# A change to a kernel

A Trainium2 kernel in raw Bass. Each change is traced through the code before it is run; then its result is given, and at the end why.

## The inputs

From the reference program:

~~~python
kernel_name = 'mk_decoder_postln_d1_seqx_r8_1e11f3'
~~~

The reference program's inputs, by name, type and shape:

~~~text
x: float32 [32, 64, 256]
ctx_512: float32 [32, 64, 64]
L0_attn_memory: float32 [256, 128]
L0_attn_Wq: float32 [1024, 256]
L0_attn_Wk: float32 [1024, 128]
L0_attn_Wv: float32 [1024, 128]
L0_attn_Wo: float32 [256, 1024]
L0_attn_log_beta: float32 [8]
L0_attn_g_state: float32 [256]
L0_attn_b_state: float32 [256]
L0_attn_g_mem: float32 [128]
L0_attn_b_mem: float32 [128]
L0_xattn_Wq: float32 [2048, 256]
L0_xattn_w_kc_q: float32 [16, 128, 192]
L0_xattn_w_kc_kv: float32 [16, 128, 64]
L0_xattn_W_qr: float32 [16, 192, 64]
L0_xattn_W_kr: float32 [16, 64, 64]
L0_xattn_Wo: float32 [256, 2048]
L0_ffn_weight: float32 [256, 256]
L0_ffn_scale_weight: float32 [256]
L0_ffn_bias: float32 [256]
~~~

## The kernel

This version passes the check below. Parts that the changes do not touch are left out, as marked.

~~~python
from contextlib import ExitStack
import concourse.bass as bass
from concourse import mybir
P = 128
F32 = mybir.dt.float32
I32 = mybir.dt.int32
ALU = mybir.AluOpType
ACT = mybir.ActivationFunctionType
AX_X = mybir.AxisListType.X
RED_MAX = bass.bass_isa.ReduceOp.max
EPS = 1e-5
BATCH, SEQ, HID = 32, 64, 256
ROWS = BATCH * SEQ
TILES = ROWS // P
SLOTS = 4
PASSES = TILES // SLOTS
CT = HID // P
HEADS, MEM = 8, 256
NT = MEM // P
STEPS = 3
XH, XD, XQ, XR = 16, 64, 192, 64
PAIRS = XH // 2
QS = XQ // 2
N_SMALL = 9
U_MAX = 1.0 - MEM ** -0.5
QUICK = dict(evals=4, first=(0.909, 1.202, 0.152), slots=SLOTS)
GENERAL = dict(evals=8, first=(1.0, 1.0, 0.0), slots=1)
LAST_STEP = 3e-3
class Pipeline:
    def __init__(self, stages, period, slots=SLOTS):
        self.slots, self.passes = slots, TILES // slots
        self.order = []
        for j in range(slots):
            for pos, *what in stages:
                at = pos + j * period / slots
                late = at >= period
                self.order.append((at - period if late else at, not late, j, late, tuple(what)))
        self.order.sort(key=lambda r: r[:3])
        self.order = [(j, late, what) for _, _, j, late, what in self.order]
    def play(self, eng, run):
        def last_use(now, k, names):
            uses = [u for u, (_, _, what) in enumerate(self.order) if what[0] in names]
            first, last = isinstance(now, int) and now == 0, isinstance(now, int) and now == self.passes
            here = [u for u in uses if u < k and not (first and self.order[u][1]) and not (last and not self.order[u][1])]
            if here:
                j, late, what = self.order[here[-1]]
                return (now - 1 if late else now), j, what
            if first:
                return None
            j, late, what = self.order[uses[-1]]
            assert not late
            return now - 1, j, what
        def stage(now, k):
            j, late, what = self.order[k]
            run(now - 1 if late else now, lambda *names: last_use(now, k, names), j, what)
        for k, (_, late, _) in enumerate(self.order):
            if not late:
                stage(0, k)
        with eng.Fori(1, self.passes) as now:
            for k in range(len(self.order)):
                stage(now, k)
        for k, (_, late, _) in enumerate(self.order):
            if late:
                stage(self.passes, k)
def memory_pipeline(evals, slots):
    step_len = 4 * evals + 4
    one = [(0, "norm_in", 0, 0), (0.3, "turn_in", 0, 0)]
    for s in range(STEPS):
        first = 4 + s * step_len
        last = first + 4 * (evals - 1)
        one += [(first - 3.6, "scores", s, 0), (first - 1.6, "row_max", s, 0)]
        for e in range(evals):
            b = first + 4 * e
            one += [(b, "resid_lo", s, e), (b + 0.1, "resid_hi", s, e), (b + 0.3, "moments", s, e),
                    (b + 1.35, "sums", s, e), (b + 1.4, "root", s, e), (b + 1.45, "inverse", s, e),
                    (b + 1.5, "newton", s, e), (b + 2.2, "clip", s, e)]
        one += [(last + 2.3, "weights", s, 0), (last + 2.6, "turn_weights", s, 0), (last + 3.9, "square_weights", s, 0)]
    one += [(last + 3.9 + 0.1, "project", 0, 0), (last + 7.0, "norm_out", 0, 0)]
    return Pipeline(one, 8 + STEPS * step_len, slots)
def latent_pipeline():
    names = ["fetch", "turn_x", "queries", "scores", "shift", "exp", "sum", "normalise", "turn_probs", "contexts",
             "project", "residual"]
    return Pipeline([(k, n) for k, n in enumerate(names)], len(names))
def dense_pipeline():
    return Pipeline([(0, "norm_in"), (1, "turn"), (2.6, "dense"), (3.3, "residual")], 4)
def prep_jobs():
    jobs = [("wk_t", i) for i in range(2)] + [("wv_t", i) for i in range(2)] + [("mem_t", 0)]
    jobs += [("k_t", i) for i in range(4)] + [("v_t", i) for i in range(4)]
    jobs += [("wo_t", i) for i in range(4)]
    jobs += [("wqr_t", i) for i in range(6)] + [("wkr_t", i) for i in range(2)]
    jobs += [("g", i) for i in range(4)]
    jobs += [("xwo_t", i) for i in range(8)]
    for i in range(4):
        jobs += [("j", 4 * i + k) for k in range(4)] + [("a", i)]
    jobs += [("b", i) for i in range(4)] + [("ffn_t", 0)]
    jobs += [("score_in", h) for h in range(HEADS)]
    jobs += [("score_step", h) for h in range(HEADS)]
    jobs += [("value_out", h) for h in range(HEADS)]
    return jobs
def decoder_kernel(nc, x, ctx_kv, memory, Wq, Wk, Wv, Wo, log_beta, g_state, b_state, g_mem, b_mem,
                   xWq, w_kc_q, w_kc_kv, W_qr, W_kr, xWo, ffn_w, ffn_scale, ffn_bias,
                   rope_cos, rope_sin, out):
    jobs = prep_jobs()
    job_no = {job: n for n, job in enumerate(jobs)}
    with ExitStack() as ctx:
        def sb(name, shape, dt=F32):
            return ctx.enter_context(nc.sbuf_tensor(name, shape, dt))
        def sem(name):
            return ctx.enter_context(nc.semaphore(name))
        def per_slot(name):
            return [sem(f"{name}{j}") for j in range(SLOTS)]
        rows = sb("rows", [P, TILES * HID])
        weights_s = sb("weights_s", [P, 3 * HEADS * 2 * HID])
        latent_q_w = sb("latent_q_w", [P, CT, XH * XD])
        latent_o_w = sb("latent_o_w", [P, PAIRS, HID])
        ffn_wt = sb("ffn_wt", [P, CT, HID])
        ident = sb("ident", [P, P])
        bias_rows = sb("bias_rows", [P, HID])
        beta = sb("beta", [P, HEADS])
        g_col, b_col = sb("g_col", [P, CT]), sb("b_col", [P, CT])
        gm_col, bm_col = sb("gm_col", [P, 1]), sb("bm_col", [P, 1])
        ffn_s = sb("ffn_s", [P, CT])
        cos_sb, sin_sb = sb("cos_sb", [P, 2, XD]), sb("sin_sb", [P, 2, XD])
        stats = sb("stats", [P, SLOTS, 6])
        mem_stats, mem_mv = sb("mem_stats", [P, NT, 6]), sb("mem_mv", [P, NT, 2])
        mem_var, mem_std, mem_rstd = (sb(n, [P, NT]) for n in ("mem_var", "mem_std", "mem_rstd"))
        tile_stats = sb("tile_stats", [P, TILES, 6])
        tile_mv = sb("tile_mv", [P, TILES, 2])
        tile_var, tile_std, tile_rstd = (sb(n, [P, TILES]) for n in ("tile_var", "tile_std", "tile_rstd"))
        small = {n: sb(n, [P, SLOTS, HEADS]) for n in
                 ("neg_max", "one_less_max", "resid_sum", "sum_mean", "sq_sum", "sq_root", "inv_sum", "gap", "delta",
                  "first_delta", "neg_u", "neg_u_raw")}
        moments = sb("moments", [P, SLOTS, HEADS, 3])
        step2, step4, unsettled = (sb(n, [P, SLOTS, HEADS]) for n in ("step2", "step4", "unsettled"))
        worst, worst_all = sb("worst", [P, 1]), sb("worst_all", [P, 1])
        too_far = sb("too_far", [P, 1])
        flag = sb("flag", [P, 1], I32)
        neg_u_start, first_scale = sb("neg_u_start", [P, 2, HEADS]), sb("first_scale", [P, 2, HEADS])
        tile_mv_flat = tile_mv[:, :, :].rearrange("p t k -> p (t k)")
        tile_stats_flat = tile_stats[:, :, :].rearrange("p t k -> p (t k)")
        work = sb("work", [P, 27648])
        def carve(region, at, *dims):
            n = 1
            for d in dims:
                n *= d
            view = region[:, at:at + n]
            if len(dims) == 1:
                return view
            names = "abcd"[:len(dims)]
            return view.rearrange(f"p ({' '.join(names)}) -> p {' '.join(names)}",
                                  **{k: d for k, d in zip(names[1:], dims[1:])})
        score_in_w = carve(weights_s, 0, HEADS, CT, MEM)
        score_step_w = carve(weights_s, 4096, HEADS, NT, MEM)
        value_out_w = carve(weights_s, 8192, HEADS, NT, HID)
        xwo_raw = carve(weights_s, 0, CT, XH * P)
# ... lines 156 to 201 left out
        banks = ctx.enter_context(nc.psum_tensor("banks", [P, 8, 512], F32))
        def pbank(b, n, *dims):
            view = banks[:, b:b + n, :].rearrange("p b n -> p (b n)")
            if not dims:
                return view
            names = "abc"[:len(dims)]
            return view.rearrange(f"p ({' '.join(names)}) -> p {' '.join(names)}",
                                  **{k: d for k, d in zip(names[1:], dims[1:])})
# ... lines 210 to 229 left out
        def slot_sems(scope, name, slots=SLOTS):
            return [scope.enter_context(nc.semaphore(f"{name}{j}")) for j in range(slots)]
        def load_x(sp, done):
            sp.dma_start(rows[:, :].rearrange("p (t c) -> p t c", c=HID),
                         x.rearrange("(t p) c -> p t c", p=P)).then_inc(done, 16)
        def x_stats(dve, loaded):
            dve.wait_ge(loaded, 16)
            for t in range(TILES):
                ins = nc.vector.bn_stats(tile_stats[:, t, :], rows[:, HID * t:HID * (t + 1)])
            ins.then_inc(x_stats_ready, 1)
        def row_norms(dve, n, step, var_ready, std_ready):
            for t in range(TILES):
                ins = nc.vector.bn_aggr(tile_mv[:, t, :], tile_stats[:, t, :])
            ins.then_inc(step, 1)
            dve.wait_ge(step, 2 * n + 1)
            nc.vector.tensor_scalar(tile_var[:, :], tile_mv[:, :, 1], EPS, None, ALU.add).then_inc(var_ready, 1)
            dve.wait_ge(std_ready, n + 1)
            nc.vector.reciprocal(tile_rstd[:, :], tile_std[:, :]).then_inc(step, 1)
            dve.wait_ge(step, 2 * n + 2)
        def row_roots(act, n, var_ready, std_ready):
            act.wait_ge(var_ready, n + 1)
            nc.scalar.activation(tile_std[:, :], tile_var[:, :], ACT.Sqrt).then_inc(std_ready, 1)
        def at_tile(tile):
            if isinstance(tile, int):
                return (rows[:, tile * HID:(tile + 1) * HID], tile_mv[:, tile, 0:1], tile_rstd[:, tile:tile + 1])
            return (rows[:, bass.ds(tile * HID, HID)], tile_mv_flat[:, bass.ds(tile * 2, 1)],
                    tile_rstd[:, bass.ds(tile, 1)])
        def store_row(pool, summed, stored_, tile, total, j):
            pool.wait_ge(summed[j], total + 1)
            if isinstance(tile, int):
                dst, st = rows[:, tile * HID:(tile + 1) * HID], tile_stats[:, tile, :]
            else:
                dst, st = rows[:, bass.ds(tile * HID, HID)], tile_stats_flat[:, bass.ds(tile * 6, 6)]
            nc.gpsimd.tensor_copy(dst, y_row[:, j, :]).then_inc(stored_[j], 1)
            nc.gpsimd.tensor_copy(st, stats[:, j, :]).then_inc(stored_[j], 1)
        with nc.Block() as block:
# ... lines 266 to 288 left out
            def _(pool):
                nc.gpsimd.memset(kckv_pad, 0.0).then_inc(pad_ready, 1)
                pool.dma_start(beta[:, :], log_beta.rearrange("(a h) -> a h", a=1).to_broadcast([P, HEADS])).then_inc(ld_small, 16)
                for col, src in ((g_col, g_state), (b_col, b_state), (gm_col, g_mem), (bm_col, b_mem), (ffn_s, ffn_scale)):
                    pool.dma_start(col[:, :], src.rearrange("(t p) -> p t", p=P),
                                   allow_slow_non_contiguous=True).then_inc(ld_small, 16)
# ... lines 295 to 302 left out
                for n, path in enumerate((QUICK, GENERAL)):
                    nc.gpsimd.memset(neg_u_start[:, n, :], -path["first"][2]).then_inc(setup, 1)
                    nc.gpsimd.memset(first_scale[:, n, :], path["first"][0]).then_inc(setup, 1)
                for sems, n in ((row_stored, 2), (kv_read, 1)):
                    for s in sems:
# ... lines 308 to 310 left out
            def evacuate(eng, which):
                def copy(dst, src):
                    if which == 0:
                        return nc.scalar.activation(dst, src, ACT.Copy)
                    return nc.vector.tensor_copy(dst, src)
                def scaled(dst, src, col):
                    if which == 0:
                        return nc.scalar.activation(dst, src, ACT.Copy, scale=col)
                    return nc.vector.tensor_scalar(dst, src, col, None, ALU.mult)
                for n, (kind, i) in enumerate(jobs):
# ... lines 321 to 325 left out
                    if kind == "mem_t":
                        eng.wait_ge(ld_small, 16 * N_SMALL)
                        ins = nc.scalar.activation(mem_t, bank[:, 0:MEM], ACT.Identity,
                                                   scale=gm_col[:, 0:1], bias=bm_col[:, 0:1])
                    elif kind == "wk_t":
                        ins = copy(wk_t[:, 512 * i:512 * (i + 1)], bank)
# ... lines 332 to 371 left out
            def _(act):
                act.wait_ge(mem_var_ready, 1)
                nc.scalar.activation(mem_std[:, :], mem_var[:, :], ACT.Sqrt).then_inc(mem_std_ready, 1)
                act.wait_ge(ld_small, 16 * N_SMALL)
                nc.scalar.activation(beta[:, :], beta[:, :], ACT.Exp).then_inc(beta_ready, 1)
                act.wait_ge(beta_ready, 1)
                nc.scalar.activation(beta[:, :], beta[:, :], ACT.Copy, scale=0.5).then_inc(beta_ready, 1)
                evacuate(act, 0)
            @block.vector
# ... lines 381 to 400 left out
            def _(pe):
                def emptied(kind, i):
                    n = job_no[(kind, i)] + 1
                    pe.wait_ge(prep_emptied[0], (n + 1) // 2)
                    if n // 2:
                        pe.wait_ge(prep_emptied[1], n // 2)
                pe.wait_ge(setup, 2)
                for n, (kind, i) in enumerate(jobs):
# ... lines 409 to 412 left out
                    T = nc.tensor.transpose
                    def M(out, lhsT, rhs, start, stop):
                        return nc.tensor.matmul(out, lhsT, rhs, start=start, stop=stop)
# ... lines 416 to 439 left out
                        for t in range(CT):
                            ins = M(bank[:, 256 * t:256 * (t + 1)], wq_raw[:, i, P * t:P * (t + 1)], k_t[:, i, :], True, True)
                    elif kind == "score_step":
                        for t in range(NT):
                            ins = M(bank[:, 256 * t:256 * (t + 1)], v_t[:, i, P * t:P * (t + 1)], k_t[:, i, :], True, True)
                    elif kind == "value_out":
                        for t in range(NT):
                            ins = M(bank[:, 256 * t:256 * (t + 1)], v_t[:, i, P * t:P * (t + 1)], wo_t[:, i, :], True, True)
                    elif kind == "wqr_t":
                        pe.wait_ge(ld_qr, 32)
                        for q in range(4):
                            ins = T(bank[0:XR, P * q:P * (q + 1)], wqr_raw[:, 4 * i + q, :], ident[:, :])
                    elif kind == "wkr_t":
                        for q in range(4):
                            ins = T(bank[0:XR, P * q:P * (q + 1)], wkr_raw[:, 4 * i + q, :], ident[:, :])
                    elif kind == "g":
                        emptied("wkr_t", 1)
                        for q in range(4):
                            h = 4 * i + q
                            for t in range(2):
                                ins = M(bank[0:QS, P * q + XD * t:P * q + XD * (t + 1)],
                                        wqr_t[0:XR, XQ * h + QS * t:XQ * h + QS * (t + 1)],
                                        wkr_t[0:XR, XD * h:XD * (h + 1)], True, True)
                    elif kind == "xwo_t":
                        pe.wait_ge(ld_xo, 16)
                        for q in range(2):
                            h = 2 * i + q
                            for t in range(CT):
                                ins = T(bank[:, 256 * q + P * t:256 * q + P * (t + 1)],
                                        xwo_raw[:, t, P * h:P * (h + 1)], ident[:, :])
                    elif kind == "j":
                        if i >= 4:
                            emptied("a", i // 4 - 1)
                        pe.wait_ge(ld_xq, 32)
                        for t in range(2):
                            ins = M(bank[0:QS, 256 * t:256 * (t + 1)], kcq_raw[:, i, QS * t:QS * (t + 1)],
                                    xwq_raw[:, i, :], True, True)
                    elif kind == "a":
                        emptied("j", 4 * i + 3)
                        for c in range(CT):
                            for q in range(4):
                                h = 4 * i + q
                                for t in range(2):
                                    ins = M(bank[:, 256 * c + XD * q:256 * c + XD * (q + 1)],
                                            j_sb[0:QS, h % 4, 256 * t + P * c:256 * t + P * (c + 1)],
                                            g_sb[0:QS, h, t, :], t == 0, t == 1)
                    elif kind == "b":
                        pe.wait_ge(ld_pad, 32)
                        emptied("xwo_t", 7)
                        for q in range(2):
                            g = 2 * i + q
                            for odd in range(2):
                                ins = M(bank[:, 256 * q:256 * (q + 1)], kckv_pad[:, 2 * g + odd, :],
                                        xwo_t[:, 2 * g + odd, :], odd == 0, odd == 1)
                    elif kind == "ffn_t":
                        pe.wait_ge(ffn_scaled_ready, CT)
                        for c in range(CT):
                            for t in range(CT):
                                ins = T(bank[:, 256 * c + P * t:256 * c + P * (t + 1)],
                                        ffn_scaled[:, t, P * c:P * (c + 1)], ident[:, :])
                    ins.then_inc(prep_filled, 1)
        def memory_attention(block, tag, evals, first, slots, always):
            pipe = memory_pipeline(evals, slots)
            def layer_sem(name):
                layer_1_sems.append(nc.alloc_semaphore(name=f"{tag}_{name}"))
                return layer_1_sems[-1]
            def layer_sems(name):
                return [layer_sem(f"{name}{j}") for j in range(slots)]
            hat_ready, turned_in, scores_ready, offset_ready = (layer_sems(n) for n in
                ("hat_ready", "turned_in", "scores_ready", "offset_ready"))
            resid_ready, moments_ready, sum_ready, sum_mean_ready, sq_ready, inv_ready, root_ready, u_ready = (
                layer_sems(n) for n in ("resid_ready", "moments_ready", "sum_ready", "sum_mean_ready", "sq_ready",
                                        "inv_ready", "root_ready", "u_ready"))
            weights_ready, weights_turned, proj_ready = (layer_sems(n) for n in
                ("weights_ready", "weights_turned", "proj_ready"))
            scores_used = layer_sems("scores_used")
            turn_emptied = layer_sems("turn_emptied")
            max_ready, pool_step, settle_step = layer_sems("max_ready"), layer_sems("pool_step"), layer_sems("settle_step")
            if always:
                summed, stored_, step, var_ready, std_ready = row_summed, row_stored, norm_step, tile_var_ready, tile_std_ready
            else:
                summed, stored_ = layer_sems("row_summed"), layer_sems("row_stored")
                step, var_ready, std_ready = (layer_sem(n) for n in ("norm_step", "var_ready", "std_ready"))
                x_loaded = layer_sem("x_loaded")
            PER = 3
            QUARTERS = 4
            T_PASS = QUARTERS * (STEPS + 2)
            def turn_count(p, stage, s, n):
                use = {"turn_in": 0, "turn_weights": 1 + s, "project": 1 + STEPS}[stage]
                return p * T_PASS + (use * QUARTERS + n)
            def turn_free(pe, before, q):
                use = before("turn_in", "turn_weights", "project")
                if use:
                    p, j, (stage, s, _) = use
                    pe.wait_ge(turn_emptied[j], turn_count(p, stage, s, q + 1 if stage == "turn_weights" else QUARTERS))
            def pool_count(p, s, e, n):
                return p * (STEPS * (evals * PER + 1)) + (s * (evals * PER + 1) + e * PER + (1 if e else 0) + n)
            def eval_count(p, s, e):
                return p * (STEPS * evals) + (s * evals + e + 1)
            def scores_count(p, s, n):
                return p * (STEPS * HEADS) + (s * HEADS + n)
            fa, fb, _ = first
            tag_no = 0 if always else 1
            def part(engine):
                def wrap(body):
                    def run(eng):
                        if always:
                            return body(eng)
                        asked = eng.alloc_register(f"{tag}_asked")
                        eng.reg_load(asked, flag[0:1, 0:1])
                        with eng.If_ne(asked, 0):
                            body(eng)
                    return engine(run)
                return wrap
            if not always:
                @part(block.sync)
                def _(sp):
                    load_x(sp, x_loaded)
            @part(block.scalar)
            def _(act):
                row_roots(act, 0, var_ready, std_ready)
                def run(p, before, j, what):
                    stage, s, e = what
                    if stage == "turn_in":
                        act.wait_ge(turned_in[j], p + 1)
                        for t in range(CT):
                            nc.scalar.activation(x_hat_t[:, j, t, :], ps_turn_flat[:, P * t:P * (t + 1)], ACT.Identity,
                                                 scale=g_col[:, t:t + 1], bias=b_col[:, t:t + 1]).then_inc(turn_emptied[j], 2)
                    elif stage in ("resid_lo", "resid_hi"):
                        half = range(0, 4) if stage == "resid_lo" else range(4, HEADS)
                        if e == 0:
                            act.wait_ge(offset_ready[j], p * STEPS + (s + 1))
                            for h in half:
                                nc.scalar.activation(resid0[:, j, h, :], ps_scores[:, h, :], ACT.Relu,
                                                     bias=small["one_less_max"][:, j, h:h + 1]).then_inc(scores_used[j], 1)
                        else:
                            act.wait_ge(u_ready[j], p * (STEPS * evals) + (s * evals + e))
                            for h in half:
                                nc.scalar.activation(resid[:, j, h, :], resid0[:, j, h, :], ACT.Relu,
                                                     bias=small["neg_u"][:, j, h:h + 1]).then_inc(resid_ready[j], 1)
                    elif stage == "root":
                        act.wait_ge(sq_ready[j], p * (STEPS * evals) + (s * evals + e + 1))
                        nc.scalar.activation(small["sq_root"][:, j, :], small["sq_sum"][:, j, :], ACT.Sqrt,
                                             scale=(fb / fa) ** 2 if e == 0 else 1.0).then_inc(root_ready[j], 1)
                    elif stage == "square_weights":
                        for q in range(4):
                            act.wait_ge(weights_turned[j], p * (STEPS * 4) + (s * 4 + q + 1))
                            nc.scalar.activation(weights_t[:, j, 2 * q:2 * q + 2, :], ps_turn_flat[:, 512 * q:512 * (q + 1)]
                                                 .rearrange("p (h n) -> p h n", h=2), ACT.Square).then_inc(turn_emptied[j], 1)
                pipe.play(act, run)
            @part(block.vector)
            def _(dve):
                if not always:
                    x_stats(dve, x_loaded)
                    dve.wait_ge(x_stats_ready, 2)
                row_norms(dve, 0, step, var_ready, std_ready)
                def run(p, before, j, what):
                    stage, s, e = what
                    if stage == "norm_in":
                        src, mean, rstd = at_tile(p * slots + j)
                        nc.vector.tensor_scalar(x_hat[:, j, :], src, mean, rstd, ALU.subtract, ALU.mult).then_inc(hat_ready[j], 1)
                    elif stage == "row_max":
                        for q in range(4):
                            dve.wait_ge(scores_ready[j], p * (STEPS * 4) + (s * 4 + q + 1))
                            ins = nc.vector.tensor_reduce(small["neg_max"][:, j, 2 * q:2 * q + 2],
                                                          ps_scores[:, 2 * q:2 * q + 2, :], AX_X, ALU.max, negate=True)
                        ins.then_inc(max_ready[j], 1)
                        dve.wait_ge(max_ready[j], p * STEPS + (s + 1))
                        nc.vector.tensor_scalar(small["one_less_max"][:, j, :], small["neg_max"][:, j, :], 1.0, None,
                                                ALU.add).then_inc(offset_ready[j], 1)
                    elif stage == "moments":
                        for h in range(0, HEADS, 2):
                            if e == 0:
                                dve.wait_ge(scores_used[j], scores_count(p, s, h + 2))
                            else:
                                dve.wait_ge(resid_ready[j], p * (STEPS * (evals - 1) * HEADS) +
                                            ((s * (evals - 1) + e - 1) * HEADS + h + 2))
                            r = (resid if e else resid0)[:, j, h:h + 2, :]
                            ins = nc.vector.bn_stats(moments[:, j, h:h + 2, :].rearrange("p h k -> p (h k)"),
                                                     r.rearrange("p h n -> p n h"))
                        ins.then_inc(moments_ready[j], 1)
                    elif stage == "inverse":
                        dve.wait_ge(sum_ready[j], eval_count(p, s, e))
                        nc.vector.reciprocal(small["inv_sum"][:, j, :], small["resid_sum"][:, j, :]).then_inc(inv_ready[j], 1)
                    elif stage == "clip":
                        dve.wait_ge(pool_step[j], pool_count(p, s, e, PER + (e == 0)))
                        nc.vector.tensor_scalar(small["neg_u"][:, j, :], small["neg_u_raw"][:, j, :], 0.0, -U_MAX,
                                                ALU.min, ALU.max).then_inc(u_ready[j], 1)
                    elif stage == "weights":
                        dve.wait_ge(u_ready[j], p * (STEPS * evals) + (s * evals + evals))
                        for h in range(HEADS):
                            ins = nc.vector.tensor_scalar(resid[:, j, h, :], resid0[:, j, h, :],
                                                          small["neg_u"][:, j, h:h + 1], 0.0, ALU.add, ALU.max)
                            if h % 2:
                                ins.then_inc(weights_ready[j], 1)
                    elif stage == "norm_out":
                        src, _, _ = at_tile(p * slots + j)
                        dve.wait_ge(proj_ready[j], p + 1)
                        dve.wait_ge(stored_[j], p * 2 + 2)
                        nc.vector.tensor_tensor(y_row[:, j, :], ps_turn_flat[:, 0:HID], src, ALU.add).then_inc(turn_emptied[j], QUARTERS)
                        dve.wait_ge(turn_emptied[j], turn_count(p, "project", 0, QUARTERS))
                        nc.vector.bn_stats(stats[:, j, :], y_row[:, j, :]).then_inc(summed[j], 1)
                pipe.play(dve, run)
            @part(block.gpsimd)
            def _(pool):
                if not always:
                    for j in range(slots):
                        pool.sem_inc(stored_[j], 2)
                def run(p, before, j, what):
                    stage, s, e = what
                    if stage == "norm_out":
                        store_row(pool, summed, stored_, p * slots + j, p, j)
                    v = {k: t[:, j, :] for k, t in small.items()}
                    if stage == "sums":
                        pool.wait_ge(moments_ready[j], eval_count(p, s, e))
                        nc.gpsimd.tensor_tensor(v["resid_sum"], moments[:, j, :, 0], moments[:, j, :, 1],
                                                ALU.mult).then_inc(sum_ready[j], 1)
                        pool.wait_ge(sum_ready[j], eval_count(p, s, e))
                        nc.gpsimd.tensor_tensor(v["sum_mean"], v["resid_sum"], moments[:, j, :, 1],
                                                ALU.mult).then_inc(sum_mean_ready[j], 1)
                        pool.wait_ge(sum_mean_ready[j], eval_count(p, s, e))
                        nc.gpsimd.tensor_tensor(v["sq_sum"], v["sum_mean"], moments[:, j, :, 2],
                                                ALU.add).then_inc(sq_ready[j], 1)
                    if stage != "newton":
                        return
                    pool.wait_ge(root_ready[j], eval_count(p, s, e))
                    pool.wait_ge(inv_ready[j], eval_count(p, s, e))
                    nc.gpsimd.tensor_tensor(v["gap"], v["sq_root"], v["sq_sum"], ALU.subtract).then_inc(pool_step[j], 1)
                    pool.wait_ge(pool_step[j], pool_count(p, s, e, 1))
                    nc.gpsimd.tensor_tensor(v["delta"], v["gap"], v["inv_sum"], ALU.mult).then_inc(pool_step[j], 1)
                    pool.wait_ge(pool_step[j], pool_count(p, s, e, 2))
                    if e == 0:
                        nc.gpsimd.tensor_tensor(v["first_delta"], v["delta"], first_scale[:, tag_no, :],
                                                ALU.mult).then_inc(pool_step[j], 1)
                        pool.wait_ge(pool_step[j], pool_count(p, s, e, 3))
                        nc.gpsimd.tensor_tensor(v["neg_u_raw"], neg_u_start[:, tag_no, :], v["first_delta"],
                                                ALU.add).then_inc(pool_step[j], 1)
                    else:
                        nc.gpsimd.tensor_tensor(v["neg_u_raw"], v["neg_u"], v["delta"], ALU.add).then_inc(pool_step[j], 1)
                    if e == evals - 1 and always:
                        pool.wait_ge(pool_step[j], pool_count(p, s, e, 3))
                        nc.gpsimd.tensor_tensor(step2[:, j, :], v["delta"], v["delta"], ALU.mult).then_inc(settle_step[j], 1)
                        pool.wait_ge(settle_step[j], p * (3 * STEPS) + (3 * s + 1))
                        nc.gpsimd.tensor_tensor(step4[:, j, :], step2[:, j, :], step2[:, j, :], ALU.mult).then_inc(settle_step[j], 1)
                        pool.wait_ge(settle_step[j], p * (3 * STEPS) + (3 * s + 2))
                        nc.gpsimd.tensor_tensor(unsettled[:, j, :], unsettled[:, j, :], step4[:, j, :],
                                                ALU.add).then_inc(settle_step[j], 1)
                        pool.wait_ge(settle_step[j], p * (3 * STEPS) + (3 * s + 3))
                pipe.play(pool, run)
            @part(block.tensor)
            def _(pe):
                def run(p, before, j, what):
                    stage, s, e = what
                    if stage == "turn_in":
                        pe.wait_ge(hat_ready[j], p + 1)
                        turn_free(pe, before, 3)
                        for t in range(CT):
                            ins = nc.tensor.transpose(ps_turn_flat[:, P * t:P * (t + 1)], x_hat[:, j, P * t:P * (t + 1)],
                                                      ident[:, :])
                        ins.then_inc(turned_in[j], 1)
                    elif stage == "scores":
                        for q in range(4):
                            if s:
                                pe.wait_ge(turn_emptied[j], turn_count(p, "turn_weights", s - 1, q + 1))
                            elif q == 0:
                                pe.wait_ge(turn_emptied[j], turn_count(p, "turn_in", 0, QUARTERS))
                            use = before("scores")
                            if use:
                                pe.wait_ge(scores_used[use[1]], scores_count(use[0], use[2][1], 2 * (q + 1)))
                            for h in (2 * q, 2 * q + 1):
                                for t in range(CT):
                                    lhsT = x_hat_t[:, j, t, :] if s == 0 else weights_t[:, j, h, P * t:P * (t + 1)]
                                    w = score_in_w if s == 0 else score_step_w
                                    ins = nc.tensor.matmul(ps_scores[:, h, :], lhsT, w[:, h, t, :],
                                                           start=(t == 0), stop=(t == CT - 1))
                            ins.then_inc(scores_ready[j], 1)
                    elif stage == "turn_weights":
                        for q in range(4):
                            pe.wait_ge(weights_ready[j], p * (STEPS * 4) + (s * 4 + q + 1))
                            turn_free(pe, before, q)
                            for h in (2 * q, 2 * q + 1):
                                for t in range(NT):
                                    ins = nc.tensor.transpose(ps_turn[:, h, t, :], resid[:, j, h, P * t:P * (t + 1)],
                                                              ident[:, :])
                            ins.then_inc(weights_turned[j], 1)
                    elif stage == "project":
                        turn_free(pe, before, 3)
                        pe.wait_ge(turn_emptied[j], turn_count(p, "turn_weights", STEPS - 1, QUARTERS))
                        for h in range(HEADS):
                            for t in range(NT):
                                ins = nc.tensor.matmul(ps_turn_flat[:, 0:HID], weights_t[:, j, h, P * t:P * (t + 1)],
                                                       value_out_w[:, h, t, :], start=(h == 0 and t == 0),
                                                       stop=(h == HEADS - 1 and t == NT - 1))
                        ins.then_inc(proj_ready[j], 1)
                pipe.play(pe, run)
        with nc.Block() as block:
            memory_attention(block, "quick", **QUICK, always=True)
        with nc.Block() as block:
            @block.vector
            def _(dve):
                nc.vector.tensor_reduce(worst[:, :], unsettled[:, :, :].rearrange("p j h -> p (j h)"), AX_X,
                                        ALU.max).then_inc(flag_step, 1)
                dve.wait_ge(flag_step, 2)
                nc.vector.tensor_scalar(too_far[:, :], worst_all[:, :], LAST_STEP ** 4, None, ALU.is_gt).then_inc(flag_step, 1)
                dve.wait_ge(flag_step, 3)
                nc.vector.tensor_copy(flag[:, :], too_far[:, :]).then_inc(flag_step, 1)
            @block.gpsimd
            def _(pool):
                pool.wait_ge(flag_step, 1)
                nc.gpsimd.partition_all_reduce(worst_all[:, :], worst[:, :], P, RED_MAX).then_inc(flag_step, 1)
        with nc.Block() as block:
            memory_attention(block, "general", **GENERAL, always=False)
        nc.clear_and_free_semaphores(layer_1_sems)
        nc.all_engine_barrier()
        pipe2 = latent_pipeline()
        with ExitStack() as scope, nc.Block() as block:
            (kv_loaded, diag_ready, lat_x_ready, l2_turned, queries_ready, l2_scores_ready, nmax_ready,
             exp_ready, sum_ready, inv_row_ready, probs_ready, probs_turned, contexts_ready, l2_proj_ready,
             q_emptied, s_emptied, p_emptied, c_emptied) = (slot_sems(scope, n) for n in (
                "kv_loaded", "diag_ready", "lat_x_ready", "l2_turned", "queries_ready", "l2_scores_ready", "nmax_ready",
                "exp_ready", "sum_ready", "inv_row_ready", "probs_ready", "probs_turned", "contexts_ready",
                "l2_proj_ready", "q_emptied", "s_emptied", "p_emptied", "c_emptied"))
            diag_zero = sem("diag_zero")
            @block.sync
            def _(sp):
                with sp.Fori(0, PASSES) as p:
                    for j in range(SLOTS):
                        sp.wait_ge(kv_read[j], p + 1)
                        src = ctx_kv.rearrange("b l d -> l b d")[:, bass.ds((p * SLOTS + j) * 2, 2), :]
                        for half in range(2):
                            sp.dma_start(kv_in[64 * half:64 * (half + 1), j, :, :], src).then_inc(kv_loaded[j], 16)
            @block.gpsimd
            def _(pool):
                nc.gpsimd.memset(kv_diag, 0.0).then_inc(diag_zero, 1)
                pool.wait_ge(diag_zero, 1)
                H = XD // 2
                def run(p, before, j, what):
                    stage = what[0]
                    if stage == "fetch":
                        pool.wait_ge(kv_loaded[j], p * 32 + 32)
                        nc.gpsimd.tensor_tensor(kv_cos[:, j, :, :], kv_in[:, j, :, :], cos_sb[:, :, :], ALU.mult)
                        nc.gpsimd.tensor_tensor(kv_rot[:, j, :, 0:H], kv_in[:, j, :, H:XD], sin_sb[:, :, 0:H], ALU.mult)
# ... lines 782 to 852 left out
            def _(pe):
                def free(before, sems, counts):
                    use = before(*counts)
                    if use:
                        p, j, what = use
                        pe.wait_ge(sems[j], p * max(counts.values()) + counts[what[0]])
                def run(p, before, j, what):
# ... lines 860 to 869 left out
                    elif stage == "queries":
                        free(before, q_emptied, {"turn_x": 2, "queries": 4})
                        pe.wait_ge(q_emptied[j], p * 4 + 2)
                        for g in range(PAIRS):
# ... lines 874 to 876 left out
                            if g % 4 == 3:
                                ins.then_inc(queries_ready[j], 1)
                    elif stage == "scores":
                        pe.wait_ge(q_emptied[j], p * 4 + 4)
                        free(before, s_emptied, {"scores": 1})
                        for g in range(PAIRS):
                            for b in range(2):
# ... lines 884 to 895 left out
                    elif stage == "contexts":
                        pe.wait_ge(p_emptied[j], p * 2 + 2)
                        free(before, c_emptied, {"contexts": 1, "project": 2})
                        for g in range(PAIRS):
                            for b in range(2):
# ... lines 901 to 903 left out
                        ins.then_inc(contexts_ready[j], 1)
                    elif stage == "project":
                        pe.wait_ge(c_emptied[j], p * 2 + 1)
                        free(before, c_emptied, {"contexts": 1, "project": 2})
                        for g in range(PAIRS):
                            ins = nc.tensor.matmul(pl_c[:, 0:2, :], lat_c_t[:, j, g, :], latent_o_w[:, g, :],
# ... lines 910 to 913 left out
        with ExitStack() as scope, nc.Block() as block:
# ... lines 915 to 917 left out
            def _(act):
                row_roots(act, 2, tile_var_ready, tile_std_ready)
                def run(p, before, j, what):
                    if what[0] == "turn":
                        act.wait_ge(l3_turned[j], p + 1)
                        nc.scalar.activation(x2_t[:, j, :, :], pd_turn[j], ACT.Copy).then_inc(x2_t_ready[j], 1)
                pipe3.play(act, run)
                row_roots(act, 3, tile_var_ready, tile_std_ready)
            @block.vector
            def _(dve):
                row_norms(dve, 2, norm_step, tile_var_ready, tile_std_ready)
                def run(p, before, j, what):
                    if what[0] == "norm_in":
                        src, mean, rstd = at_tile(p * SLOTS + j)
                        nc.vector.tensor_scalar(x2[:, j, :], src, mean, rstd, ALU.subtract, ALU.mult).then_inc(x2_ready[j], 1)
                    elif what[0] == "residual":
                        dve.wait_ge(dense_ready[j], p + 1)
                        dve.wait_ge(row_stored[j], p * 2 + (4 * PASSES + 2))
                        dve.wait_ge(biased[j], p + 1)
                        nc.vector.tensor_tensor(y_row[:, j, :], pd_dense[j], x2_bias[:, j, :], ALU.add).then_inc(dense_read[j], 1)
                        dve.wait_ge(dense_read[j], p + 1)
                        nc.vector.bn_stats(stats[:, j, :], y_row[:, j, :]).then_inc(row_summed[j], 1)
# ... lines 940 to 949 left out
            def _(pool):
                def run(p, before, j, what):
                    if what[0] == "turn":
                        pool.wait_ge(x2_ready[j], p + 1)
                        nc.gpsimd.tensor_tensor(x2_bias[:, j, :], x2[:, j, :], bias_rows[:, :], ALU.add).then_inc(biased[j], 1)
                    elif what[0] == "residual":
                        store_row(pool, row_summed, row_stored, p * SLOTS + j, p + 2 * PASSES, j)
                pipe3.play(pool, run)
            @block.tensor
            def _(pe):
                def run(p, before, j, what):
                    if what[0] == "turn":
                        pe.wait_ge(x2_ready[j], p + 1)
                        for t in range(CT):
                            ins = nc.tensor.transpose(pd_turn[j][:, t, :], x2[:, j, P * t:P * (t + 1)], ident[:, :])
                        ins.then_inc(l3_turned[j], 1)
                    elif what[0] == "dense":
                        pe.wait_ge(x2_t_ready[j], p + 1)
                        for t in range(CT):
                            ins = nc.tensor.matmul(pd_dense[j], x2_t[:, j, t, :], ffn_wt[:, t, :], start=(t == 0),
                                                   stop=(t == CT - 1))
                        ins.then_inc(dense_ready[j], 1)
                pipe3.play(pe, run)
            @block.sync
            def _(sp):
                for j in range(SLOTS):
                    sp.sem_inc(stored[j], 16)
                with sp.Fori(0, PASSES) as p:
                    for j in range(SLOTS):
                        sp.wait_ge(out_ready[j], p + 1)
                        sp.dma_start(out[bass.ds((p * SLOTS + j) * P, P), :], out_row[:, j, :]).then_inc(stored[j], 16)
                for j in range(SLOTS):
                    sp.wait_ge(stored[j], 16 * (PASSES + 1))
_INS = ["x", "ctx_512", "L0_attn_memory", "L0_attn_Wq", "L0_attn_Wk", "L0_attn_Wv", "L0_attn_Wo", "L0_attn_log_beta",
# ... lines 984 to 986 left out
def rope_tables():
    import numpy as np
    inv_freq = (1.0 / np.float32(10000.0) ** (np.arange(0, XD, 2, dtype=np.float32) / np.float32(XD))).astype(np.float32)
    freqs = np.arange(SEQ, dtype=np.float32)[:, None] * inv_freq[None, :]
    cos = np.repeat(np.cos(freqs), 2, axis=-1)
    sin = np.repeat(np.sin(freqs), 2, axis=-1)
    sin[:, :XD // 2] *= -1.0
    return [np.ascontiguousarray(np.tile(t.astype(np.float32), (2, 2))) for t in (cos, sin)]
def kernel(**inputs):
# ... lines 996 to 1001 left out
    def add(name, a):
        arrays[f"in_{name}_dram"] = a
        args.append(nc.dram_tensor(f"in_{name}_dram", a.shape, mybir.dt.from_np(a.dtype), kind="ExternalInput").ap())
# ... lines 1005 to 1010 left out
    out = nc.dram_tensor("out_0_dram", (ROWS, HID), F32, kind="ExternalOutput").ap()
# ... lines 1012 to 1015 left out
~~~

## The check

Each version is built for the chip and then run in the instruction-level simulator with its race detector on. The run must end, and the outputs must be finite and agree with the reference within bounds. A version can fail by a data race, a semaphore race, a deadlock, NaN or inf, wrong values, a read of memory that it has not written, or a refusal by the build. The simulator fills memory that was never written with NaN and refuses most reads of bytes that still belong to an earlier tile.

## Change 1, to the kernel above

~~~diff
--- before.py
+++ after.py
@@ -75,8 +75,8 @@
                     (b + 1.35, "sums", s, e), (b + 1.4, "root", s, e), (b + 1.45, "inverse", s, e),
                     (b + 1.5, "newton", s, e), (b + 2.2, "clip", s, e)]
         one += [(last + 2.3, "weights", s, 0), (last + 2.6, "turn_weights", s, 0), (last + 3.9, "square_weights", s, 0)]
-    one += [(last + 3.9 + 0.1, "project", 0, 0), (last + 7.0, "norm_out", 0, 0)]
-    return Pipeline(one, 8 + STEPS * step_len, slots)
+    one += [(last + 3.9 + 0.1, "project", 0, 0), (last + 6.25, "norm_out", 0, 0)]
+    return Pipeline(one, 0 + STEPS * step_len, slots)
 def latent_pipeline():
     names = ["fetch", "turn_x", "queries", "scores", "shift", "exp", "sum", "normalise", "turn_probs", "contexts",
              "project", "residual"]
~~~

### Trace

1. The diff, hunk by hunk.
- In `memory_pipeline`, `norm_out` moves from `last + 7.0` to `last + 6.25`. It touches `ps_turn_flat[:, 0:HID]`, `y_row`, `stats`, `turn_emptied`, `summed` and `stored_`.
- The period drops from `8 + STEPS * step_len` to `0 + STEPS * step_len`. This changes the common order of the stages, for both QUICK and GENERAL. Shapes and counts stay.

2. Numbers for QUICK. `step_len` = 4*4+4 = 20, so the period is 60 (was 68) and the slot offset is 15 (was 17). ROWS = 2048, TILES = 16, PASSES = 4. For s=2, first = 44 and last = 56. Thus `project` sits at 60.0 and `norm_out` at 62.25. The largest position is 62.25+45 = 107.25, below 120, so one wrap suffices.

3. Slot 0 around the wrap, in one loop trip `now`: `project` at 0.0 (late, pass now-1), `norm_in` at 0, `turn_in` at 0.3 (pass now), `scores` at 0.4, `norm_out` at 2.25 (late, pass now-1), `row_max` at 2.4. If rounding left `project` just under 60, it would come last in the preceding trip, which leaves the same use before `turn_in`.

4. Does the build assertion `assert not late` fire? For `project` in slot 0 at the head of the order, the last turn use is `turn_weights` of slot 0, s=2, at 58.6, not late. For `scores` at 0.4 the last use is slot 1, s=2, at 15.4+40 = 55.4, not late. The assertion holds.

5. Is `x_hat` or `rows` overwritten too early? `norm_in` of pass now writes `x_hat[:, 0]`, whose reader `turn_in` of pass now-1 finished long before: the scores of that pass depended on it. `norm_out` reads tile (now-1)*4, another tile than `norm_in` reads. No clash there.

6. May `turn_in` overwrite the `project` result in `ps_turn_flat`? PE calls `turn_free(pe, before, 3)`. The last use is `project`, slot 0, pass now-1, so PE waits for `turn_emptied[0]` >= (now-1)*20 + 4*4 + 4 = 20*now. For now=1 that is 20. The increments of pass 0 are: ACT `turn_in` 2*2 = 4, `square_weights` 3*4 = 12, `norm_out` 4. Without `norm_out` the value is 16. The data is protected, but PE now stands at `turn_in` until DVE has executed `norm_out` of slot 0.

7. Can DVE reach `norm_out` at 2.25? The question is what lies between 0.3 and 2.25. Eval starts are 4+20s+4e+15j. Slot 3, s=0, e=3 gives 4+12+45 = 61, wrapped to 1.0 and late. So `resid_lo` is at 1.0, `resid_hi` at 1.1 and `moments` at 1.3. DVE therefore runs `moments` of slot 3 before `norm_out` of slot 0.

8. What does that `moments` need? e=3, so it waits on `resid_ready[3]`, first for p*(3*3*8) + (0*3+2)*8 + 2. With p = 0 that is 18. The evals e=1 and e=2 supplied 16, at 53 and 57 of the preceding piece. The rest come from ACT's `resid_lo` and `resid_hi` at 1.0 and 1.1.

9. Can ACT reach 1.0? Its order has `turn_in` of slot 0 at 0.3 first, with `act.wait_ge(turned_in[j], p + 1)`, which is 2 for pass 1. That increment comes from PE's `turn_in` of pass 1, which step 6 shows blocked. The wait stands in ACT's program before the slot 3 activations, and a queue in FIFO order cannot pass it (the Trainium skill, "PSUM — Partial Sum Buffer", gives ScalarE and VectorE strict FIFO queues).

10. The cycle at now = 1: PE `turn_in` slot 0 waits for DVE `norm_out` slot 0; DVE stands earlier at `moments` slot 3; that waits for ACT `resid_lo` slot 3; ACT stands earlier at `turn_in` slot 0; that waits for PE `turn_in` slot 0. No other increment reaches 20 on `turn_emptied[0]`, since all its producers for pass 0 are counted in step 6. Pool's `sums` and `newton` only wait further downstream.

11. In the earlier schedule, `norm_out` at 63 of slot 0 came before 68, so the next `turn_in` in slot 0 never preceded it. The new period removes that separation. GENERAL has one slot: period 108, `norm_out` wraps to 2.25, `row_max` is at 2.4, and no other slot's work stands between, so that path shows no such cycle. It is never reached.

12. Forecast: the buffers remain guarded by their counts, so no race comes first. The four-edge wait cycle is fixed by program order, independent of timing, and closes in the first loop trip of the quick path. The run is expected to hang there.

Verdict before the run: it deadlocks (chance of passing: 3 in 100).

### Result

The version deadlocked.

~~~text
DeadlockException: Deadlock detected!
simulate(): machine quiescent with 10 timeline(s) still parked — deadlock:
  Core 0: PL waits for ACT, ACT waits for PE, PE waits for DVE, DVE waits for PL.
  The program has branches, so an instruction said to be still to come may never run.
  Core 0: PL is stuck at I-19982 (FusedRegOps, just before kernel.py:667): quick_root_ready1 (Sem180) is 8 and must be >= 9. ACT I-1284 (Activation, kernel.py:582) would add 1, but comes 4 instructions after I-1274, where ACT is stuck; 15 more instructions would add to it.
  Core 0: ACT is stuck at I-1274 (EventSemaphore, just before kernel.py:566): quick_turned_in0 (Sem143) is 1 and must be >= 2. PE I-10650 (Matmult, kernel.py:697) would add 1, but comes 1 instruction after I-10649, where PE is stuck.
  Core 0: PE is stuck at I-10649 (Matmult, kernel.py:697): quick_turn_emptied0 (Sem203) is 16 and must be >= 20. DVE I-3775 (TensorTensor, kernel.py:639) would add 4, but comes 11 instructions after I-3734, where DVE is stuck; 15 more instructions would add to it.
  Core 0: DVE is stuck at I-3734 (TensorScalarPtr, kernel.py:626): quick_pool_step1 (Sem212) is 26 and must be >= 30. PL I-7228 (TensorTensor, kernel.py:667) would add 1, but comes 1 in
~~~

## Trying a fix

Steps 6 and 10 found it: `quick_turn_emptied0` is 16, needing 20. DVE stops earlier, at slot 1's clip (1.2): `quick_pool_step1` 26 of 30, behind Pool's `quick_root_ready1`, 8 of 9, and ACT's `turn_in`. The message is cut there. `norm_out` must fall between `project` and the next `turn_in`.

~~~diff
--- before.py
+++ after.py
@@ -76,5 +76,5 @@
                     (b + 1.5, "newton", s, e), (b + 2.2, "clip", s, e)]
         one += [(last + 2.3, "weights", s, 0), (last + 2.6, "turn_weights", s, 0), (last + 3.9, "square_weights", s, 0)]
-    one += [(last + 3.9 + 0.1, "project", 0, 0), (last + 6.25, "norm_out", 0, 0)]
+    one += [(last + 3.9 + 0.1, "project", 0, 0), (last + 4.25, "norm_out", 0, 0)]
     return Pipeline(one, 0 + STEPS * step_len, slots)
 def latent_pipeline():
~~~

`norm_out` now wraps to 0.25, after `project` at 0.0 and before `turn_in` at 0.3, in both paths and for every slot offset. Each printed wait then points to an earlier place in the common order, so no cycle should remain. Counts and the shortened period stay. The remaining risk is an ordering fault that the hang hid, such as a race on a buffer reused across the tighter wrap; the printed guards speak against one. Chance of passing: 91 in 100.

The patched version passed the check.

The run confirms that the wait cycle is gone and that no race shows; the patched version was not run on a chip. The patch cures the fault and keeps period 60. It gives up slack: `norm_out` follows `project` by 0.25, not 2.25. "Each printed wait then points to an earlier place" is false: ACT's `turn_in` waits for PE's at the same place. "Must" is too strict: `norm_out` may also stand after `turn_in` in the order, so long as no DVE stage ahead of it needs an engine that `turn_in` holds; in the quick path the first such stage is slot 1's `clip` at 1.2.

## Why change 1 failed

The rule comes from the code's program order on each engine: a stage that waits for a shared buffer must not stand ahead of work that the stage freeing that buffer needs, whether directly or through a stage placed before it on its own engine. In the first kernel the `norm_out` of slot 0 at 63 preceded the next `turn_in` at 68.3. A chip would hang too (not run): these waits are unsatisfiable, which the Trainium skill's page on debugging hangs names as a cause.

The trace in hindsight. The forecast was right. Step 6 decided it, with 16 against 20 exactly as printed; steps 9 and 10 found ACT and PE where the message has them.

Step 10, "DVE stands earlier at `moments` slot 3": that stage is at 1.3, but DVE stops sooner, at slot 1's `clip` at 1.2. Step 10, "Pool's `sums` and `newton` only wait further downstream": Pool's `newton` of slot 1 is a link of the reported cycle. Step 12, "four-edge wait cycle": the cycle set out in step 10 has three cross-engine waits; the reported one, through Pool, has four.

The slot 3 path is also blocked by ACT, but DVE never gets to it. The result settles that the hang comes in the quick path. The patched version passed with `norm_out` moved alone.

To carry over. When a pipeline's period is shortened so that a stage wraps past the next pass's first stage, list each engine's order between the wait for a shared buffer and the stage that releases it, and take the earliest stage there that needs an engine already blocked.
